# A change to a kernel

A Trainium2 kernel in raw Bass. Each change is traced through the code before it is run; then its result is given, and at the end why.

## The inputs

From the reference program:

~~~python
kernel_name = 'mk_vit_tower_cls_d2_tok_img1024_r4_274b4b'
~~~

The reference program's inputs, by name, type and shape:

~~~text
x: float32 [64, 3, 64, 64]
cls_tok: float32 [1, 1, 256]
L0_tok_W: float32 [768, 256]
L0_attn_Wr: float32 [256, 256]
L0_attn_Wk: float32 [256, 256]
L0_attn_Wv: float32 [256, 256]
L0_attn_Wo: float32 [256, 256]
L0_attn_r_mu: float32 [256]
L0_attn_k_mu: float32 [256]
L0_attn_v_mu: float32 [256]
L0_attn_w: float32 [256]
L0_attn_u: float32 [256]
L0_ffn_gate_w: float32 [1024, 256]
L0_ffn_up_w: float32 [1024, 256]
L0_ffn_down_w: float32 [256, 1024]
L0_ffn_s_in: float32 [1]
L0_ffn_s_in_down: float32 [1]
L1_attn_Wq: float32 [256, 1024]
L1_attn_Wk: float32 [256, 1024]
L1_attn_Wv: float32 [256, 1024]
L1_attn_Wo: float32 [1024, 256]
L1_attn_bo: float32 [256]
L1_ffn_gate_w: float32 [64, 256]
L1_ffn_gate_b: float32 [64]
L1_ffn_w1: float32 [64, 176, 256]
L1_ffn_w2: float32 [64, 256, 176]
L1_ffn_w3: float32 [64, 176, 256]
L1_ffn_ws1: float32 [352, 256]
L1_ffn_ws2: float32 [256, 352]
L1_ffn_ws3: float32 [352, 256]
~~~

## The kernel

This version passes the check below. Parts that the changes do not touch are left out, as marked.

~~~python
from contextlib import ExitStack
import concourse.bass as bass
from concourse import mybir
F32 = mybir.dt.float32
BF16 = mybir.dt.bfloat16
F32R = mybir.dt.float32r
I32 = mybir.dt.int32
U32 = mybir.dt.uint32
ALU = mybir.AluOpType
ACT = mybir.ActivationFunctionType
AX = mybir.AxisListType
RMAX = bass.bass_isa.ReduceOp.max
P = 128
B, T, D = 64, 17, 256
N = B * T
NT = -(-N // P)
DC = D // P
CH = 4
CW = N // CH
CB = B // CH
# ... lines 21 to 37 left out
E, TOPK, CAP = 64, 6, 128
EI = 176
EH = EI // 2
SI = 2 * EI
SIC = [(0, 128), (128, 256), (256, 352)]
SKIP = 8192
EB = 8
LATE = 4
SG = CAP // EB
XW = D + E + E // 2
# ... lines 48 to 54 left out
    return a.broadcast_to(shape)
def need(eng, semaphore, count):
    if not (isinstance(count, int) and count <= 0):
        eng.wait_ge(semaphore, count)
# ... lines 59 to 64 stand in the diff
    def restart(self, at=0):
        self.at = at
    def cut(self, shape, dt=F32):
        n = 1
# ... lines 69 to 81 left out
def build(nc, A, out):
    with ExitStack() as ctx:
        def sem(name):
            return ctx.enter_context(nc.semaphore(name))
# ... lines 86 to 89 left out
        ps = ctx.enter_context(nc.psum_tensor("ps", [P, 8, 512], F32))
# ... lines 91 to 93 left out
        ident = sb("ident", [P, P])
# ... lines 95 to 116 left out
        lay8 = sb("lay8_sb", [P, EB + SG + 1])
# ... lines 118 to 120 left out
        reg1 = Region(early.enter_context(nc.sbuf_tensor("region1", [P, R1W], F32)), R1W)
# ... lines 122 to 198 left out
        w2 = [reg1.cut([EH, 2, D]) for _ in range(4)]
# ... lines 200 to 215 left out
        group = reg2.cut([E, N], BF16)
# ... lines 217 to 219 left out
        code = reg2.cut([P, N])
        best8 = reg2.cut([P, EB])
        wide8 = reg2.cut([P, SG, EB])
        slotf = reg2.cut([P, E])
# ... lines 224 to 226 left out
        xb = [reg2.cut([P, XW]) for _ in range(EB)]
        assert reg2.at <= attn_at
        es = [reg2.cut([P, EI]) for _ in range(2)]
        eh = [reg2.cut([P, EI]) for _ in range(2)]
        xbT = [reg2.cut([P, DC, CAP]) for _ in range(2)]
# ... lines 232 to 259 left out
        spot_e = [nTh[:, 0, :], nTh[:, 1, :], nTl[:, 0, :], nTl[:, 1, :]]
        gate_l = cuts(at_word(R1 + gate_at, DC * E, "gate_low"), 0, [DC, E])
        w2_low = at_word(R1 + w2_at, 4 * 2 * D, "w2_low")
        w2_l = [cuts(w2_low, k * 2 * D, [2, D])[0:EH] for k in range(4)]
        ehT_h, ehT_l = ([cuts(pairs_low, (2 * u + k) * 2 * CAP, [2, CAP])[0:EH] for k in range(2)] for u in range(2))
# ... lines 265 to 268 left out
        w2_h = [cuts(high, k * 2 * D, [2, D])[0:EH] for k in range(2)]
# ... lines 270 to 350 left out
        s_w2 = sems("s_w2", 4)
# ... lines 352 to 360 left out
        s_hsh = sem("s_hsh")
        s_z = sem("s_z")
        s_h4 = sem("s_h4")
# ... lines 364 to 370 stand in the diff
        s_w2l = sem("s_w2l")
# ... lines 372 to 380 stand in the diff
        s_before = sem("s_before")
        s_group = sem("s_group")
        s_rep = sem("s_rep")
        s_val = sem("s_val")
        s_wide = sem("s_wide")
        s_tabps = sem("s_tabps")
        s_tab = sem("s_tab")
        s_slot = sem("s_slot")
        s_back = sems("s_back", NT)
        s_sum = sem("s_sum")
        s_late = sem("s_late")
# ... lines 392 to 394 left out
        def slot_of(table, e):
            return table[:, e:e + 1] if isinstance(e, int) else table[:, bass.ds(e, 1)]
# ... lines 397 to 399 left out
        def tiles(x, a, b):
            return x[:, a:b, :] if b < NT else x[0:rows(a), a, :]
        LN_PARTS = [(0, 6), (6, NT)]
# ... lines 403 to 408 stand in the diff
            return 4 + g % 4 if k == 2 else g % 2
        RKV = [(1, 0), (2, 0), (1, 1), (2, 1), (0, 0), (0, 1)]
        MIXED = {1: 2, 2: 4, 0: 6}
# ... lines 412 to 414 left out
        def _(sp):
# ... lines 416 to 449 left out
            sp.dma_start(lay8[:, :], A["lay8"]).then_inc(s_wo1, 16)
# ... lines 451 to 456 left out
            for e in range(4):
                sp.dma_start(w13[e], A["moe_w13"][e]).then_inc(s_w13[e], 16)
                sp.dma_start(w2[e], A["moe_w2"][e]).then_inc(s_w2[e], 16)
# ... lines 460 to 465 left out
                sp.dma_start(x_rows[t * P:t * P + rows(t), 0:D], xn[0:rows(t), t, :]).then_inc(s_xrow, 16)
            def load13(e, m):
                need(sp, s_eh13, e - 3)
# ... lines 469 to 475 stand in the diff
            sp.dma_start(x_rows[0:(NT - 1) * P, D:XW].rearrange("(t p) d -> p t d", p=P),
                         xpk[:, 0:NT - 1, :]).then_inc(s_xrow, 16)
            sp.dma_start(x_rows[(NT - 1) * P:N, D:XW], xpk[0:rows(NT - 1), NT - 1, :]).then_inc(s_xrow, 16)
# ... lines 479 to 484 left out
            for j in range(4):
                sp.wait_ge(s_add[j], 16 * (E - LATE) // 4)
# ... lines 487 to 495 left out
        def _(pool):
            nc.gpsimd.memset(ident[:, :], 0.0).then_inc(s_const, 1)
# ... lines 498 to 506 left out
            nc.gpsimd.affine_select(out=ident[:, :], in_=ident[:, :], compare_op=ALU.not_equal, fill=1.0, base=0,
# ... lines 508 to 510 left out
            nc.gpsimd.tensor_copy(ident_bf[:, :], ident[:, :]).then_inc(s_ident, 1)
# ... lines 512 to 556 left out
            nc.gpsimd.tensor_tensor(h[:, :, :], h[:, :, :], bc(bo, 1, NT), ALU.add).then_inc(s_hbo, 1)
# ... lines 558 to 568 left out
            for j in range(EB):
                nc.gpsimd.memset(xb[j], 0.0).then_inc(s_xbz, 1)
            pool.wait_ge(s_xbz, 9)
            nc.gpsimd.memset(first[:, :, 0:1], 0.0).then_inc(s_xbz, 1)
            nc.gpsimd.tensor_copy(spread_e, bc(ident[0:E, 0:E], 2, SG)).then_inc(s_xbz, 1)
            nc.gpsimd.iota(code, [[-1, N]], SKIP, 0, allow_small_or_imprecise_dtypes=True).then_inc(s_xbz, 1)
# ... lines 575 to 577 left out
            def gated_shared(k):
# ... lines 579 to 581 left out
                nc.gpsimd.tensor_tensor(hsh[0:m, ic, q * CW:(q + 1) * CW], shg[k % 3][0:m, :], shu[k % 3][0:m, :],
                                        ALU.mult).then_inc(s_hsh, 1)
            for k in range(9):
                gated_shared(k)
            pool.wait_ge(s_xrow, 16 * (NT + 2))
            pool.wait_ge(s_yzero, 16)
            last_token = pool.to_reg(N - 1)
            last_row = pool.to_reg(N * TOPK)
# ... lines 590 to 599 stand in the diff
            def put(e, m8):
                m = m8 % 4
                pool.wait_ge(s_yb, e + 1)
                pool.wait_ge(s_sld, e + 1)
                nc.gpsimd.indirect_dma_start(
# ... lines 605 to 614 stand in the diff
            for e in range(3, 5):
                gather(e, 0, e)
            gated_shared(10)
            gated_shared(11)
            run_steps(pool_step)
        @block.tensor
        def _(pe):
            def ln(k, lo=0, hi=len(groups)):
                pe.wait_ge(s_ident, 2)
                for g in range(lo, hi):
# ... lines 625 to 629 left out
                    for t in range(a, b):
                        for c in range(DC):
                            last = nc.tensor.transpose(
                                ps[:, ln_bank(k, g), c * 256 + (t - a) * P:c * 256 + (t - a) * P + rows(t)],
                                xn[0:rows(t), t, c * P:(c + 1) * P], ident[0:rows(t), 0:rows(t)])
                    last.then_inc(ln_tr[k], 1)
            def product(out, parts_a, parts_b, first, last):
                nc.tensor.matmul(out, parts_a[0], parts_b[0], start=first, stop=False)
                nc.tensor.matmul(out, parts_a[0], parts_b[1], start=False, stop=False)
                return nc.tensor.matmul(out, parts_a[1], parts_b[0], start=False, stop=last)
# ... lines 640 to 661 left out
            def transpose_weight(m):
                pe.wait_ge(s_wq, m + 1)
                for c in range(2):
# ... lines 665 to 667 left out
                    bank = ps[:, k % 2, :].bitcast(BF16)
                    for j in range(8):
                        src = wqb[m][:, j * D + c * P:j * D + (c + 1) * P] if m < 2 else \
# ... lines 671 to 711 left out
            def transpose_tokens(g):
                pe.wait_ge(s_xq, g + 1)
                pe.wait_ge(s_wT, 6 if g == 2 else 4)
                bank = ps[:, min(g, 1), :].bitcast(BF16)
# ... lines 716 to 730 left out
            def transpose_hidden(t):
# ... lines 732 to 734 left out
                bank = ps[:, 6, :].bitcast(BF16)
# ... lines 736 to 767 left out
            def attention(n, j):
# ... lines 769 to 773 left out
                if project:
# ... lines 775 to 797 left out
                    for g in range(4):
# ... lines 799 to 801 left out
                        for t in range(4):
                            mm = nc.tensor.transpose(
                                ps[:, b, t * P:(t + 1) * P],
                                vT[:, 16 * g + 4 * t:16 * g + 4 * t + 4, :].rearrange("p b t -> p (b t)"),
                                ident[:, :])
# ... lines 807 to 837 left out
            def shared(k):
                q, ic = k // 3, k % 3
                a, b = SIC[ic]
                for u in range(2):
                    n = 2 * k + u
                    bank = n % 4 if n < 6 else n % 2
                    if n >= 4:
                        pe.wait_ge(s_sh_ev, n - 3 if n < 6 else n - 1)
                    for c in range(DC):
                        cs = slice(q * CW, (q + 1) * CW)
# ... lines 848 to 861 stand in the diff
                    project(t, HP - 1, HP)
                else:
                    pe.wait_ge(s_h3, t - 3)
# ... lines 865 to 874 left out
            for q in range(CH):
# ... lines 876 to 880 left out
                cs = slice(q * CW, (q + 1) * CW)
                for c in range(DC):
                    mm = product(ps[0:E, 6 + q % 2, 0:CW], (gate_h[:, c, :], gate_l[:, c, :]),
                                 (nTh[:, c, cs], nTl[:, c, cs]), c == 0, c == 1)
                mm.then_inc(s_lq, 1)
            pe.wait_ge(s_lgT, CH)
            logits = ps[:, 4:6, :].rearrange("p a b -> p (a b)")
            nc.tensor.transpose(logits[:, (NT - 1) * E:NT * E], lgT[:, 0:P], ident[0:E, 0:E])
            for t in range(NT):
                mm = nc.tensor.transpose(logits[0:rows(t), t * E:(t + 1) * E], lgT[:, t * P:t * P + rows(t)], ident[0:E, 0:E])
            mm.then_inc(s_logit, 1)
            second_shared(0, 2)
            second_shared(1, 3)
# ... lines 894 to 905 left out
            second_shared(2, 4)
            second_shared(3, 2)
            shared(7)
            def spread_groups(bank, q, c):
# ... lines 910 to 947 stand in the diff
                    pe.wait_ge(s_xbT, n + 1)
                    pe.wait_ge(s_w13[m], 4 * (n - m) + 16)
                    need(pe, s_eh, n - 1)
                    for c in range(DC):
# ... lines 952 to 990 stand in the diff
            pe.wait_ge(s_late, LATE)
            pe.wait_ge(s_ehl, E)
            def late_sums(t, j, more):
                mm = None
                for u in range(2):
                    mm = nc.tensor.matmul(ps[0:rows(t), SUM_BANK[t], 0:D], spot_e[j][:, t * P:t * P + rows(t)],
                                          y_parts[j][:, u, :], start=(j == 0 and u == 0),
                                          stop=(j == LATE - 1 and u == 1 and not more))
                return mm
            def row_sums(t):
                pe.wait_ge(s_back[t], 16)
                for k in range(TOPK):
                    mm = nc.tensor.matmul(ps[0:rows(t), SUM_BANK[t], 0:D], ident[0:rows(t), 0:rows(t)],
                                          picked[t][0:rows(t), k * D:(k + 1) * D], start=False, stop=(k == TOPK - 1))
                mm.then_inc(s_sum, 1)
            for j in range(LATE - 1):
                pe.wait_ge(s_late, LATE + j + 1)
                for t in range(6):
                    late_sums(t, j, t in PE_TILES)
            pe.wait_ge(s_late, 2 * LATE)
            for t in range(6):
                late_sums(t, LATE - 1, t in PE_TILES).then_inc(s_sum, 1)
            for t in range(6, NT):
                if t == NT - 1:
                    pe.wait_ge(s_fin, 1)
                for j in range(LATE):
# ... lines 1017 to 1021 left out
        def _(act):
            def squares(k, lo, hi):
                for t in range(lo, hi):
                    r = slice(0, rows(t))
                    act.wait_ge((s_h0, s_h1, s_h2, s_h3)[k], t + 1)
                    nc.scalar.activation(xn[r, t, :], h[r, t, :], ACT.Square, scale=-float(D), bias=hsum[r, t:t + 1],
# ... lines 1028 to 1034 left out
            def ln(k, lo=0, hi=len(groups)):
                for g in range(lo, hi):
# ... lines 1037 to 1039 left out
                    nc.scalar.activation((nT if k < 2 else nTh)[:, :, a * P:a * P + w],
                                         ps[:, ln_bank(k, g), :].rearrange("p (c n) -> p c n", c=DC)[:, :, 0:w],
                                         ACT.Copy).then_inc(ln_nT[k], 1)
# ... lines 1043 to 1048 left out
            nc.scalar.activation(cls2[:, :], cls_raw[:, :], ACT.Copy).then_inc(s_cls, 1)
# ... lines 1050 to 1078 left out
            for s in (1, 2, 0):
                for c in range(DC):
                    nc.scalar.activation(mix[s][:, c, :].rearrange("p (b t) -> p b t", t=T)[:, :, 1:T],
                                         nT[:, c, :].rearrange("p (b t) -> p b t", t=T)[:, :, 0:T - 1],
                                         ACT.Copy, scale=omu[:, s, c:c + 1]).then_inc(s_shift, 1)
            def move_weight(m):
                for k in (2 * m, 2 * m + 1):
                    act.wait_ge(s_wtr, k + 1)
                    bank = ps[:, k % 2, :].bitcast(BF16)
                    if m < 2:
                        nc.scalar.activation(wT[m][:, k % 2, :], bank, ACT.Copy).then_inc(s_wT, 1)
                    else:
                        nc.scalar.activation(wT[2][:, :, (k % 2) * P:(k % 2 + 1) * P],
                                             bank.rearrange("p (j n) -> p j n", j=IC), ACT.Copy).then_inc(s_wT, 1)
            act.wait_ge(s_scanz, 1)
            n = 0
            for s, o in RKV:
                for q in range(CH):
                    act.wait_ge(s_rkv, n + 1)
                    src = ps[:, 2 + n % 6, 0:CW]
                    cs = slice(q * CW, (q + 1) * CW)
                    if s == 0:
                        nc.scalar.activation(sig[:, o, cs], src, ACT.Sigmoid).then_inc(s_rkv_ev, 1)
# ... lines 1102 to 1107 left out
                    else:
                        nc.scalar.activation(vv[:, o, cs], src, ACT.Copy).then_inc(s_rkv_ev, 1)
# ... lines 1110 to 1117 left out
            def move_tokens(g):
                act.wait_ge(s_xtr, g + 1)
                w = 2 * P + rows(3 * g + 2)
                nc.scalar.activation(xqT[:, :, g * 3 * P:g * 3 * P + w],
                                     ps[:, min(g, 1), :].bitcast(BF16)[:, 0:6 * P].rearrange(
                                         "p (c n) -> p c n", c=DC)[:, :, 0:w], ACT.Copy).then_inc(s_xqT, 1)
# ... lines 1124 to 1132 left out
            def high_part(n, j):
                act.wait_ge(s_wpair[j], 16 * (n // 2 + 1) if isinstance(n, int) else (n - j) * 8 + 16)
                nc.scalar.activation(wpair_h[j], wpair[j], ACT.Copy).then_inc(s_whi, 1)
# ... lines 1136 to 1139 left out
            for n in range(NT + 4):
                if n < NT:
# ... lines 1142 to 1145 left out
                    nc.scalar.activation(gate[n % 2][r, :], ps[r, 2:4, :].rearrange("p a b -> p (a b)"),
                                         ACT.Silu, scale=alp[r, 0:1]).then_inc(s_gate, 1)
# ... lines 1148 to 1153 left out
                if 0 <= n - 3 < NT:
# ... lines 1155 to 1158 left out
                    nc.scalar.activation(hqT[t % 2][:, :, 0:rows(t)],
                                         ps[:, 6, :].bitcast(BF16).rearrange("p (j n) -> p j n", j=IC)[:, :, 0:rows(t)],
                                         ACT.Copy).then_inc(s_hqT, 1)
# ... lines 1162 to 1174 left out
            def move(n, j):
                first = 0 if isinstance(n, int) and n == 0 else 4 * HPF * n - 8
                if not (isinstance(n, int) and n == HP):
                    for k in range(12):
# ... lines 1179 to 1184 left out
                        src = ps[:, q, 0:CW]
                        if k // 4 == 0:
                            nc.scalar.activation(qT[:, CB * q:CB * (q + 1), 0:T], src.rearrange("p (b t) -> p b t", t=T),
                                                 ACT.Copy, scale=0.125).then_inc(s_evac, 1)
# ... lines 1189 to 1194 left out
                        else:
                            nc.scalar.activation(vT[:, CB * q:CB * (q + 1), 0:T], src.rearrange("p (b t) -> p b t", t=T),
                                                 ACT.Copy).then_inc(s_evac, 1)
                    for g in range(4):
                        act.wait_ge(s_fill, first + 13 + g)
                        nc.scalar.activation(vp[j][:, 4 * g:4 * g + 4, :].rearrange("p a b -> p (a b)"), ps[:, g, :],
                                             ACT.Copy).then_inc(s_evac, 1)
                    first += 16
                if not (isinstance(n, int) and n == 0):
                    for g in range(8):
                        act.wait_ge(s_fill, first + 1 + g)
                        for hd in range(2):
# ... lines 1207 to 1210 left out
                            ins = nc.scalar.activation(
                                dst.rearrange("p (k w) -> p k w", k=2),
                                ps[f, g % 4, 0:4 * GW].rearrange("p (k h w) -> p k h w", k=2, h=2)[:, :, hd, :], ACT.Copy)
                        ins.then_inc(s_evac, 1)
            act.wait_ge(s_zero, 3)
            for n in range(HP + 1):
                if n == HP:
                    exponents(n - 1)
                    act.wait_ge(s_moew, 16 * 7)
                    for k in range(2):
                        nc.scalar.activation(shared_h[k], shared_w[k], ACT.Copy)
                    nc.scalar.activation(gate_h, gate_w, ACT.Copy).then_inc(s_whi, 1)
                move(n, n % 2)
            def shared_halves(k):
                m = SIC[k % 3][1] - SIC[k % 3][0]
                if k >= 3:
                    act.wait_ge(s_hsh, k - 2)
                for u, (dst, func) in enumerate(((shg, ACT.Silu), (shu, ACT.Copy))):
                    act.wait_ge(s_sh, 2 * k + u + 1)
                    bank = (2 * k + u) % 4 if k < 3 else u
                    nc.scalar.activation(dst[k % 3][0:m, :], ps[0:m, bank, 0:CW], func).then_inc(s_sh_ev, 1)
# ... lines 1232 to 1242 left out
            for q in range(CH):
                act.wait_ge(s_lq, q + 1)
                nc.scalar.activation(lgT[:, q * CW:(q + 1) * CW], ps[0:E, 6 + q % 2, 0:CW], ACT.Copy).then_inc(s_lgT, 1)
            nc.scalar.activation(gsum[:, 0:1], mhalf[:, 0:1], ACT.Exp)
            act.wait_ge(s_glg, 1)
            nc.scalar.activation(lg, lg, ACT.Exp).then_inc(s_gexp, 1)
            nc.scalar.activation(spare, mhalf[:, 0:1], ACT.Silu)
            for k in range(3, 3 * CH):
# ... lines 1251 to 1285 stand in the diff
            chain = [0]
            def link(ins):
                chain[0] += 1
# ... lines 1289 to 1291 left out
            def add_rows(t, bank, scale, done):
                r = slice(0, rows(t))
                V.scalar_tensor_tensor(out=h[r, t, :], in0=ps[r, bank, 0:D], scalar=scale, in1=h[r, t, :], op0=ALU.mult,
                                       op1=ALU.add, accum_out=hsum[r, t:t + 1]).then_inc(done, 1)
# ... lines 1296 to 1304 left out
            def ln_variance(k, part):
                a, b = LN_PARTS[part]
                dve.wait_ge(s_sq, NT * k + b)
                V.tensor_scalar(veps[:, a:b], hvar[:, a:b], float(D) ** -3, EPS, ALU.mult, ALU.add).then_inc(ln_pow, 1)
            def ln_finish(k, part):
# ... lines 1310 to 1313 left out
                link(V.tensor_scalar(nwt[:, a:b], nwt[:, a:b], -0.5, 1.5, ALU.mult, ALU.add))
# ... lines 1315 to 1317 left out
            def block_scales(am, sc, low, scb, g, twice=False):
                link(V.tensor_scalar(sc[0], am, gs6[:, g:g + 1], 448.0, ALU.mult, ALU.min))
                link(V.tensor_scalar(low, sc[0], 2.0 ** -6, None, ALU.max))
                link(V.scalar_tensor_tensor(out=sc[1], in0=low, scalar=E_MAGIC, in1=sc[0], op0=ALU.mult, op1=ALU.add))
                if twice:
                    link(V.scalar_tensor_tensor(out=scb.rearrange("p (b r) -> p b r", r=2), in0=bc(low, 2, 2), scalar=E_MAGIC,
                                                in1=bc(sc[1], 2, 2), op0=ALU.mult, op1=ALU.subtract))
# ... lines 1325 to 1383 left out
            V.scalar_tensor_tensor(out=cls2[:, :], in0=cls2[:, :].bitcast(F32), scalar=cls_row[:, 1:2], in1=cls_raw[:, :],
                                   op0=ALU.mult, op1=ALU.add).then_inc(s_clsb, 1)
# ... lines 1386 to 1413 left out
            for i, s in enumerate((1, 2, 0)):
                for c in range(DC):
                    dve.wait_ge(s_shift, 2 * i + c + 1)
                    V.scalar_tensor_tensor(out=mix[s][:, c, :], in0=nT[:, c, :], scalar=rvec[:, s, c:c + 1],
                                           in1=mix[s][:, c, :], op0=ALU.mult, op1=ALU.add).then_inc(s_mix, 1)
            dve.wait_ge(s_msk, 4)
            by_t = lambda a: a.rearrange("p (b t) -> p b t", t=T)
            def gated_state(o):
                dve.wait_ge(s_rkv_ev, (5 + o) * CH)
                V.tensor_tensor(vv[:, o, :], sA[o], sig[:, o, :], ALU.mult).then_inc(s_y0, 1)
            for o in range(DC):
                dve.wait_ge(s_d0, 7)
                dve.wait_ge(s_rkv_ev, (2 * o + 1) * CH)
# ... lines 1427 to 1429 left out
                dve.wait_ge(s_rkv_ev, (2 * o + 2) * CH)
# ... lines 1431 to 1487 left out
            def low_part(n, j):
                dve.wait_ge(s_whi, n + 1)
                V.tensor_tensor(wpair_l[j], wpair[j], wpair_h[j].bitcast(F32), ALU.subtract).then_inc(s_wlo, 1)
# ... lines 1491 to 1550 left out
            def low_parts(k, lo, hi):
                for g in range(lo, hi):
# ... lines 1553 to 1555 left out
                    V.tensor_tensor(nTl[:, :, a * P:a * P + w],
                                    ps[:, ln_bank(k, g), :].rearrange("p (c n) -> p c n", c=DC)[:, :, 0:w],
                                    nTh[:, :, a * P:a * P + w].bitcast(F32), ALU.subtract).then_inc(ln_low[k], 1)
            def softmax(n, j):
                for half in range(2):
                    dve.wait_ge(s_qk, 2 * n + half + 1)
                    for hd in range(2):
                        bias = alibi[:, 2 * n + hd, :] if isinstance(n, int) else \
                            alibi[:, bass.ds(2 * n + hd, 1), :].rearrange("p a b -> p (a b)")
                        for q in range(4):
                            r = slice(SLOT * q, SLOT * q + SLOT)
                            s0 = GT * hd + 8 * half
                            last = V.tensor_tensor(
# ... lines 1569 to 1572 left out
                    last.then_inc(s_ext, 1)
# ... lines 1574 to 1577 left out
                V.tensor_tensor(s, s, bc(smx, 2, T), ALU.subtract).then_inc(s_sub, 1)
                dve.wait_ge(s_exp, n + 1)
                V.tensor_reduce(ssum, s, AX.X, ALU.add).then_inc(s_att, 1)
# ... lines 1581 to 1585 left out
                need(dve, s_spread, 4 * n)
# ... lines 1587 to 1597 left out
            for k in range(2):
                V.tensor_tensor(shared_l[k], shared_w[k], shared_h[k].bitcast(F32), ALU.subtract)
            V.tensor_tensor(gate_l, gate_w, gate_h.bitcast(F32), ALU.subtract).then_inc(s_wlo, 1)
# ... lines 1601 to 1609 left out
                    low_parts(3, 0, 2)
            ln_variance(3, 1)
            low_parts(3, 2, 3)
            ln_finish(3, 1)
# ... lines 1614 to 1620 stand in the diff
            prob, nth16 = xpk[:, :, 0:E], xpk.bitcast(BF16)[:, :, 2 * E:3 * E]
            link(V.tensor_reduce(gmx, logits, AX.X, ALU.max))
            V.tensor_tensor(lg, logits, bc(gmx, 2, E), ALU.subtract).then_inc(s_glg, 1)
            shared_sum(0, 2)
            dve.wait_ge(s_gexp, 1)
            link(V.tensor_reduce(gsum, lg, AX.X, ALU.add))
            link(V.reciprocal(gsum, gsum))
            link(V.tensor_tensor(prob, lg, bc(gsum, 2, E), ALU.mult))
            link(V.tensor_tensor(rank, prob, bc(gate_b, 1, NT), ALU.add))
# ... lines 1630 to 1640 left out
            link(V.tensor_tensor_scan(nth.rearrange("p t e -> p (t e)"), first.rearrange("p t e -> p (t e)"),
                                      selb.rearrange("p t e -> p (t e)"), 0.0, ALU.mult, ALU.add))
            V.tensor_copy(nth16, nth).then_inc(s_xpk, 1)
            shared_sum(1, 3)
            dve.wait_ge(s_before, 1)
            link(V.tensor_scalar(group32, ps[0:E, 5:8, :].rearrange("p a b -> p (a b)")[:, 0:N], 256.0 - 0.4375, G_MAGIC,
                                 ALU.add, ALU.add))
            V.tensor_scalar(group, group32, G_MAGIC, None, ALU.subtract).then_inc(s_group, 1)
            def mask_groups(src, a, w):
                V.scalar_tensor_tensor(out=val[:, a:a + w], in0=src, scalar=lay8[:, EB + SG:EB + SG + 1], in1=code[:, a:a + w],
                                       op0=ALU.is_equal, op1=ALU.mult).then_inc(s_val, 1)
            def best_slots(q):
# ... lines 1653 to 1663 stand in the diff
                        dve.wait_ge(s_got[e % 4], 4 * (e - e % 4) + 16)
                dve.wait_ge(s_slot, q + 1)
                V.tensor_scalar(sloti[:, to:to + EB], slotf[:, at:at + EB], 0.0, None, ALU.add).then_inc(s_tab, 1)
            shared_sum(2, 4)
            dve.wait_ge(s_rep, 3)
            mask_groups(ps[:, 5:8, :].rearrange("p a b -> p (a b)")[:, 0:N], 0, N)
            best_slots(0)
            widen_slots(0)
            shared_sum(3, 2)
            keep_slots(0)
            shared_sum(4, 3)
            dve.wait_ge(s_rep, 6)
            mask_groups(ps[:, 5:8, :].rearrange("p a b -> p (a b)")[:, 0:N], 0, N)
            best_slots(1)
            widen_slots(1)
            shared_sum(5, 4)
# ... lines 1680 to 1703 stand in the diff
                    need(dve, s_add[m], 4 * (n - 8 - m) + 16)
                    dve.wait_ge(s_slot, b + 1)
                    V.scalar_tensor_tensor(out=sld[m8], in0=slot_of(slotf, n), scalar=float(TOPK),
                                           in1=slot_of(xb[m8].bitcast(BF16), 2 * (D + E) + n), op0=ALU.mult,
# ... lines 1708 to 1733 stand in the diff
                dve.wait_ge(s_back[t], 16)
                p = picked[t][r, :].rearrange("p (k d) -> p k d", k=TOPK)
                link(V.tensor_tensor(p[:, 0:3, :], p[:, 0:3, :], p[:, 3:6, :], ALU.add))
                link(V.tensor_tensor(p[:, 0, :], p[:, 0, :], p[:, 1, :], ALU.add))
                link(V.tensor_tensor(h[r, t, :], h[r, t, :], p[:, 2, :], ALU.add))
                link(V.tensor_tensor(h[r, t, :], h[r, t, :], p[:, 0, :], ALU.add))
            def add_sums(t):
                r = slice(0, rows(t))
                dve.wait_ge(s_sum, NT + 1 + PE_TILES.index(t) if t in PE_TILES else t + 1)
                V.tensor_tensor(h[r, t, :], ps[r, SUM_BANK[t], 0:D], h[r, t, :], ALU.add).then_inc(s_fin, 1)
# ... lines 1744 to 1758 left out
def kernel(**inputs):
# ... lines 1760 to 1792 left out
    lay |= {
# ... lines 1794 to 1799 left out
        "lay8": np.concatenate([np.repeat(np.eye(8), 16, 0), np.tile(np.eye(16), (8, 1)),
# ... lines 1801 to 1809 left out
~~~

## The check

Each version is built for the chip and then run in the instruction-level simulator with its race detector on. The run must end, and the outputs must be finite and agree with the reference within bounds. A version can fail by a data race, a semaphore race, a deadlock, NaN or inf, wrong values, a read of memory that it has not written, or a refusal by the build. The simulator fills memory that was never written with NaN and refuses most reads of bytes that still belong to an earlier tile. The race detector takes semaphore waits and drains, with what follows from them, as order. Queue order serves between TensorE's matmuls and transposes, except in the row-tile case below; on another engine it does not order a compute instruction's write after an earlier compute instruction's read, whatever the distance. It also counts as data races, when nothing orders them, two engines on one PSUM bank and 32-partition quadrant, reads included; two matmuls from different row tiles of one tiling mode into one bank and quadrant; and two Pool instructions in which different Q7 cores both read or both write the same 16 partitions, the cores being counted from each operand's start partition. A wait on an engine's compute instruction covers its earlier compute instructions. Most reads of SBUF or PSUM bytes last written under another tensor's name are refused, padding included.

## Change 1, to the kernel above

~~~diff
--- before.py
+++ after.py
@@ -59,6 +59,12 @@
 def run_steps(step):
     for n in range(-5, E + 3):
         step(n, n // EB, n % EB)
+def tokens_turned(e):
+    return e + 1
+def hidden_turned(e):
+    return e + 4
+def rows_made(e):
+    return e + 5
 class Region:
     def __init__(self, tile, words):
         self.tile, self.words, self.at = tile, words, 0
@@ -364,7 +370,7 @@
         s_sld = sem("s_sld")
         s_got = sems("s_got", 4)
         s_xbz = sem("s_xbz")
-        s_xtb = sem("s_xtb")
+        s_step = sem("s_step")
         s_xbT = sem("s_xbT")
         s_ehl = sem("s_ehl")
         s_w2h = sem("s_w2h")
@@ -372,9 +378,7 @@
         s_eh13 = sem("s_eh13")
         s_es = sem("s_es")
         s_eh = sem("s_eh")
-        s_ehtr = sem("s_ehtr")
         s_ehT = sem("s_ehT")
-        s_y = sem("s_y")
         s_yb = sem("s_yb")
         s_add = sems("s_add", 4)
         s_xpk = sem("s_xpk")
@@ -403,6 +407,7 @@
         SUM_BANK = [0, 1, 2, 3, 4, 6, 5, 7, 0]
         PE_TILES = (1, 3, 5)
         MIX_BANK = [2, 3, 4, 5, 6, 7, 0, 1, 2]
+        HT_BANK = (4, 1)
         def ln_bank(k, g):
             if k == 3:
                 return (0, 1, 5, 4, 5)[g]
@@ -469,7 +474,7 @@
                 sp.dma_start(w13[m], A["moe_w13"][e] if isinstance(e, int) else
                              A["moe_w13"][bass.ds(e, 1)].rearrange("e p c n -> p (e c) n")).then_inc(s_w13[m], 16)
             def load2(e, m):
-                need(sp, s_y, e - 3)
+                sp.wait_ge(s_step, rows_made(e - 4))
                 sp.dma_start(w2[m], A["moe_w2"][e] if isinstance(e, int) else
                              A["moe_w2"][bass.ds(e, 1)].rearrange("e p c n -> p (e c) n")).then_inc(s_w2[m], 16)
             sp.wait_ge(s_xpk, 1)
@@ -590,10 +595,10 @@
             def gather(e, b, m8):
                 m = m8 % 4
                 at = EB * (b % 2) + m8
-                pool.wait_ge(s_tab, b + 1)
-                need(pool, s_xtb, e - 7)
-                need(pool, s_sld, e - 7)
-                need(pool, s_got[m], 4 * (e - 4 - m) + 16)
+                if m8 == 0:
+                    pool.wait_ge(s_tab, b + 1)
+                if e < EB:
+                    need(pool, s_got[m], 4 * (e - 4 - m) + 16)
                 nc.gpsimd.indirect_dma_start(
                     out=xb[m8], out_offset=None, in_=x_rows, in_offset=bass.IndirectOffsetOnAxis(ap=sloti[:, at:at + 1], axis=0),
                     bounds_check=last_token, oob_is_err=False).then_inc(s_got[m], 16)
@@ -605,10 +610,10 @@
                     out=y_rows, out_offset=bass.IndirectOffsetOnAxis(ap=sld[m8], axis=0), in_=yb[m], in_offset=None,
                     bounds_check=last_row, oob_is_err=False).then_inc(s_add[m], 16)
             def pool_step(n, b, m8):
+                if 0 <= n - 3 < E - LATE:
+                    put(n - 3, (m8 - 3) % EB)
                 if 5 <= n + 5 < E:
                     gather(n + 5, b + (m8 + 5) // EB, (m8 + 5) % EB)
-                if 0 <= n - 3 < E - LATE:
-                    put(n - 3, (m8 - 3) % EB)
             for e in range(3):
                 gather(e, 0, e)
             gated_shared(9)
@@ -848,14 +853,16 @@
                         mm = product(ps[0:b - a, bank, 0:CW], (shared_h[u][:, c, a:b], shared_l[u][:, c, a:b]),
                                      (nTh[:, c, cs], nTl[:, c, cs]), c == 0, c == 1)
                     mm.then_inc(s_sh, 1)
-            def second_shared(t, bank):
-                pe.wait_ge(s_hsh, 3 * -(-min((t + 1) * P, N) // CW))
-                need(pe, s_h4, t - 2)
+            def shared_rows(t, bank):
                 for ic in range(3):
                     w = SIC[ic][1] - SIC[ic][0]
                     mm = nc.tensor.matmul(ps[0:rows(t), bank, 0:D], hsh[0:w, ic, t * P:t * P + rows(t)],
                                           shared_w2[0:w, ic, :], start=(ic == 0), stop=(ic == 2))
-                mm.then_inc(s_z, 1)
+                return mm
+            def second_shared(t, bank):
+                pe.wait_ge(s_hsh, 3 * -(-min((t + 1) * P, N) // CW))
+                need(pe, s_h4, t - 2)
+                shared_rows(t, bank).then_inc(s_z, 1)
             pe.wait_ge(s_evac, 4 * HPF * HP)
             for t in range(NT):
                 if t < 4:
@@ -910,38 +917,50 @@
                 a, w = c * 512, min(512, N - c * 512)
                 e0 = EB * q
                 src = spread_e[:, e0:e0 + EB, :] if isinstance(q, int) else spread_e[:, bass.ds(e0, EB), :]
-                nc.tensor.matmul(ps[:, bank, 0:w], src.rearrange("p e g -> p (e g)"), group[:, a:a + w],
-                                 start=True, stop=True).then_inc(s_rep, 1)
+                return nc.tensor.matmul(ps[:, bank, 0:w], src.rearrange("p e g -> p (e g)"), group[:, a:a + w],
+                                        start=True, stop=True)
             def place_slots(q):
                 pe.wait_ge(s_wide, q + 1)
-                nc.tensor.matmul(ps[:, 6, 0:EB], wide8.rearrange("p g j -> p (g j)"), lay8[:, 0:EB],
-                                 start=True, stop=True).then_inc(s_tabps, 1)
+                return nc.tensor.matmul(ps[:, 6, 0:EB], wide8.rearrange("p g j -> p (g j)"), lay8[:, 0:EB],
+                                        start=True, stop=True)
             pe.wait_ge(s_xbz, 12)
             pe.wait_ge(s_group, 1)
             for c in range(3):
-                spread_groups(5 + c, 0, c)
+                spread_groups(5 + c, 0, c).then_inc(s_rep, 1)
             shared(8)
             shared(9)
-            place_slots(0)
+            place_slots(0).then_inc(s_tabps, 1)
             second_shared(4, 3)
             pe.wait_ge(s_tab, 1)
             for c in range(3):
-                spread_groups(5 + c, 1, c)
+                spread_groups(5 + c, 1, c).then_inc(s_rep, 1)
             second_shared(5, 4)
             shared(10)
-            place_slots(1)
+            place_slots(1).then_inc(s_tabps, 1)
             shared(11)
             pe.wait_ge(s_sh_ev, 6 * CH)
+            def turn_hidden(e, k):
+                pe.wait_ge(s_eh, e + 1)
+                need(pe, s_ehl, e - 1)
+                for c in range(2):
+                    mm = nc.tensor.transpose(ps[0:EH, HT_BANK[k % 2], c * P:(c + 1) * P], eh[k % 2][:, c * EH:(c + 1) * EH],
+                                             ident[:, :])
+                return mm
+            def second_product(e, k):
+                pe.wait_ge(s_ehl, e + 1)
+                pe.wait_ge(s_w2l, 2 * (e + 1))
+                need(pe, s_yb, e - 1)
+                if e < 2:
+                    pe.wait_ge(s_h4, 7 + 2 * e)
+                if e - 1 > E - LATE:
+                    pe.wait_ge(s_late, e - 1 - (E - LATE) + LATE)
+                for c in range(2):
+                    mm = product(ps[:, 5 + 2 * (k % 2), 0:D], (ehT_h[k % 2][:, c, :], ehT_l[k % 2][:, c, :]),
+                                 (w2_h[k % 2][:, c, :], w2_l[k][:, c, :]), c == 0, c == 1)
+                return mm
             def pe_step(n, b, m8):
                 m = m8 % 4
-                if 0 <= n + 1 < E:
-                    e, k = n + 1, (m + 1) % 4
-                    pe.wait_ge(s_got[k], 4 * (e - k) + 16)
-                    need(pe, s_xbT, e - 1)
-                    for c in range(DC):
-                        mm = nc.tensor.transpose(ps[:, k % 2, c * P:(c + 1) * P], xb[(m8 + 1) % EB][:, c * P:(c + 1) * P],
-                                                 ident[:, :])
-                    mm.then_inc(s_xtb, 1)
+                last = None
                 if n == 0:
                     pe.wait_ge(s_h4, 6)
                 if 0 <= n < E:
@@ -952,39 +971,39 @@
                         mm = nc.tensor.matmul(ps[:, 2 + m % 2, 0:2 * EI], xbT[m % 2][:, c, :], w13[m][:, c, :],
                                               start=(c == 0), stop=(c == DC - 1))
                     mm.then_inc(s_eh13, 1)
-                if 0 <= n - 1 < E:
-                    e, k = n - 1, (m - 1) % 4
-                    pe.wait_ge(s_eh, e + 1)
-                    need(pe, s_ehl, e)
-                    for c in range(2):
-                        mm = nc.tensor.transpose(ps[0:EH, 4, c * P:(c + 1) * P], eh[k % 2][:, c * EH:(c + 1) * EH],
-                                                 ident[:, :])
-                    mm.then_inc(s_ehtr, 1)
+                if n == 0:
+                    pe.wait_ge(s_hsh, 3 * CH)
+                    pe.wait_ge(s_slot, 2)
+                    shared_rows(6, 5)
+                    shared_rows(7, 6)
+                if 0 <= n - 1 < E - 1:
+                    last = turn_hidden(n - 1, (m - 1) % 4)
+                if n == 1:
+                    shared_rows(8, 7)
                 if 0 <= n - 2 < E:
-                    e, k = n - 2, (m - 2) % 4
-                    pe.wait_ge(s_ehl, e + 1)
-                    pe.wait_ge(s_w2l, 2 * (e + 1))
-                    need(pe, s_yb, e - 1)
-                    if e - 1 > E - LATE:
-                        pe.wait_ge(s_late, e - 1 - (E - LATE) + LATE)
-                    for c in range(2):
-                        mm = product(ps[:, 5 + 2 * (k % 2), 0:D], (ehT_h[k % 2][:, c, :], ehT_l[k % 2][:, c, :]),
-                                     (w2_h[k % 2][:, c, :], w2_l[k][:, c, :]), c == 0, c == 1)
-                    mm.then_inc(s_y, 1)
-                if m8 < 3 and 0 <= n < E - 2 * EB:
-                    q, c = b + 2, m8
+                    last = second_product(n - 2, (m - 2) % 4)
+                if n == E:
+                    last = turn_hidden(n - 1, (m - 1) % 4)
+                if m8 in (2, 4, 6) and 0 <= n < E - 2 * EB:
+                    q, c = b + 2, m8 // 2 - 1
                     if c:
                         pe.wait_ge(s_val, 3 * q - 4 + c)
                     else:
                         pe.wait_ge(s_tab, q)
+                        if b == 0:
+                            pe.wait_ge(s_h4, 8)
                     spread_groups(6, q, c)
-                if m8 == 3 and 0 <= b < 3:
-                    pe.wait_ge(s_val, 3 * b + 5)
-                    second_shared(6 + b, 6)
-                if m8 == 5 and 0 <= n < E - 2 * EB:
-                    if b < 3:
-                        pe.wait_ge(s_h4, 7 + b)
-                    place_slots(b + 2)
+                if m8 == 0 and EB <= n < E - EB:
+                    place_slots(b + 1)
+                if 0 <= n + 2 < E:
+                    e = n + 2
+                    pe.wait_ge(s_got[e % 4], 4 * (e - e % 4) + 16)
+                    need(pe, s_xbT, e)
+                    for c in range(DC):
+                        last = nc.tensor.transpose(ps[:, 0, c * P:(c + 1) * P], xb[e % EB][:, c * P:(c + 1) * P],
+                                                   ident[:, :])
+                if last is not None:
+                    last.then_inc(s_step, 1)
             run_steps(pe_step)
             pe.wait_ge(s_yb, E)
             pe.wait_ge(s_h4, NT)
@@ -1251,35 +1270,33 @@
                 shared_halves(k)
             def act_step(n, b, m8):
                 m = m8 % 4
-                if 0 <= n - 3 < E:
-                    e, k = n - 3, (m - 3) % 4
-                    act.wait_ge(s_y, e + 1)
+                if 0 <= n < E:
+                    act.wait_ge(s_eh13, n + 1)
+                    need(act, s_eh, n - 1)
+                    nc.scalar.activation(es[m % 2], ps[:, 2 + m % 2, 0:EI], ACT.Silu).then_inc(s_es, 1)
+                if 0 <= n - 1 < E:
+                    e, k = n - 1, (m - 1) % 4
+                    act.wait_ge(s_w2[k], 4 * (e - k) + 16)
+                    if e >= 2:
+                        act.wait_ge(s_step, rows_made(e - 2))
+                    nc.scalar.activation(w2_h[k % 2], w2[k], ACT.Copy).then_inc(s_w2h, 1)
+                    act.wait_ge(s_step, hidden_turned(e))
+                    nc.scalar.activation(ehT_h[k % 2], ps[0:EH, HT_BANK[k % 2], 0:2 * P].rearrange("p (c n) -> p c n", c=2),
+                                         ACT.Copy).then_inc(s_ehT, 1)
+                if 0 <= n + 2 < E:
+                    e, k = n + 2, (m + 2) % 4
+                    act.wait_ge(s_step, tokens_turned(e))
+                    nc.scalar.activation(xbT[k % 2], ps[:, 0, 0:2 * P].rearrange("p (c n) -> p c n", c=DC),
+                                         ACT.Copy).then_inc(s_xbT, 1)
+                if 0 <= n - 2 < E:
+                    e, k = n - 2, (m - 2) % 4
+                    act.wait_ge(s_step, rows_made(e))
                     if e < E - LATE:
                         need(act, s_add[k], 4 * (e - 4 - k) + 16)
                         nc.scalar.activation(yb[k], ps[:, 5 + 2 * (k % 2), 0:D], ACT.Copy).then_inc(s_yb, 1)
                     else:
                         nc.scalar.activation(y_parts[e - E + LATE][:, 0, :], ps[:, 5 + 2 * (k % 2), 0:D],
                                              ACT.Copy).then_inc(s_yb, 1)
-                if 0 <= n + 1 < E:
-                    e, k = n + 1, (m + 1) % 4
-                    act.wait_ge(s_xtb, e + 1)
-                    need(act, s_eh13, e - 1)
-                    nc.scalar.activation(xbT[k % 2], ps[:, k % 2, 0:2 * P].rearrange("p (c n) -> p c n", c=DC),
-                                         ACT.Copy).then_inc(s_xbT, 1)
-                if 0 <= n < E:
-                    act.wait_ge(s_eh13, n + 1)
-                    need(act, s_eh, n - 1)
-                    nc.scalar.activation(es[m % 2], ps[:, 2 + m % 2, 0:EI], ACT.Silu).then_inc(s_es, 1)
-                if 0 <= n - 1 < E:
-                    e, k = n - 1, (m - 1) % 4
-                    act.wait_ge(s_ehtr, e + 1)
-                    need(act, s_y, e - 1)
-                    nc.scalar.activation(ehT_h[k % 2], ps[0:EH, 4, 0:2 * P].rearrange("p (c n) -> p c n", c=2),
-                                         ACT.Copy).then_inc(s_ehT, 1)
-                if 0 <= n < E:
-                    act.wait_ge(s_w2[m], 4 * (n - m) + 16)
-                    need(act, s_y, n - 1)
-                    nc.scalar.activation(w2_h[m % 2], w2[m], ACT.Copy).then_inc(s_w2h, 1)
             run_steps(act_step)
         @block.vector
         def _(dve):
@@ -1614,7 +1631,8 @@
             low_parts(3, 3, len(groups))
             def shared_sum(t, bank):
                 r = slice(0, rows(t))
-                dve.wait_ge(s_z, t + 1)
+                if t < 6:
+                    dve.wait_ge(s_z, t + 1)
                 V.tensor_tensor(h[r, t, :], ps[r, bank, 0:D], h[r, t, :], ALU.add).then_inc(s_h4, 1)
             dve.wait_ge(s_logit, 1)
             logits = ps[:, 4:6, :].rearrange("p a b -> p (a b)")[:, 0:NT * E].rearrange("p (t e) -> p t e", e=E)
@@ -1653,11 +1671,13 @@
                 dve.wait_ge(s_val, q + 1 if q < 2 else 3 * q - 1)
                 link(V.max(best8, val))
             def widen_slots(q):
-                need(dve, s_tabps, q)
+                if q < 2:
+                    need(dve, s_tabps, q)
                 V.tensor_tensor(wide8, bc(best8, 1, SG), bc(lay8[:, EB:EB + SG], 2, EB), ALU.mult).then_inc(s_wide, 1)
             def keep_slots(q):
                 at, to = EB * q, EB * (q % 2)
-                dve.wait_ge(s_tabps, q + 1)
+                if q < 2:
+                    dve.wait_ge(s_tabps, q + 1)
                 V.tensor_scalar(slotf[:, at:at + EB], ps[:, 6, 0:EB], -1.0, float(SKIP), ALU.mult, ALU.add).then_inc(s_slot, 1)
                 for e in range(at - EB - 2, at - EB):
                     if e >= 0:
@@ -1680,24 +1700,10 @@
             keep_slots(1)
             def dve_step(n, b, m8):
                 m = m8 % 4
-                if m8 in (1, 2, 3) and 0 <= n < E - 2 * EB:
-                    q, c = b + 2, m8 - 1
-                    a, w = c * 512, min(512, N - c * 512)
-                    dve.wait_ge(s_rep, 3 * q + c + 1)
-                    mask_groups(ps[:, 6, 0:w], a, w)
-                if 0 <= n - 1 < E:
-                    k = (m - 1) % 4
-                    dve.wait_ge(s_w2h, n)
-                    V.tensor_tensor(w2_l[k][:, 0, :], w2[k][:, 0, :], w2_h[k % 2][:, 0, :].bitcast(F32),
-                                    ALU.subtract).then_inc(s_w2l, 1)
-                if m8 == 4 and 0 <= b < 3:
-                    shared_sum(6 + b, 6)
-                if m8 == 6 and 0 <= n < E - 2 * EB:
-                    keep_slots(b + 2)
                 if 0 <= n < E:
                     dve.wait_ge(s_es, n + 1)
                     dve.wait_ge(s_got[m], 4 * (n - m) + 16)
-                    need(dve, s_ehtr, n - 1)
+                    dve.wait_ge(s_step, hidden_turned(n - 2))
                     V.scalar_tensor_tensor(out=eh[m % 2], in0=es[m % 2], scalar=slot_of(xb[m8], D + n),
                                            in1=ps[:, 2 + m % 2, EI:2 * EI], op0=ALU.mult, op1=ALU.mult).then_inc(s_eh, 1)
                 if 0 <= n < E - LATE:
@@ -1708,26 +1714,38 @@
                                            op1=ALU.add).then_inc(s_sld, 1)
                 if 0 <= n - 1 < E:
                     e, k = n - 1, (m - 1) % 4
+                    dve.wait_ge(s_w2h, n)
+                    for c in range(2):
+                        V.tensor_tensor(w2_l[k][:, c, :], w2[k][:, c, :], w2_h[k % 2][:, c, :].bitcast(F32),
+                                        ALU.subtract).then_inc(s_w2l, 1)
                     dve.wait_ge(s_ehT, e + 1)
-                    need(dve, s_y, e - 1)
-                    V.tensor_tensor(ehT_l[k % 2], ps[0:EH, 4, 0:2 * P].rearrange("p (c n) -> p c n", c=2),
+                    V.tensor_tensor(ehT_l[k % 2], ps[0:EH, HT_BANK[k % 2], 0:2 * P].rearrange("p (c n) -> p c n", c=2),
                                     ehT_h[k % 2].bitcast(F32), ALU.subtract).then_inc(s_ehl, 1)
-                    V.tensor_tensor(w2_l[k][:, 1, :], w2[k][:, 1, :], w2_h[k % 2][:, 1, :].bitcast(F32),
-                                    ALU.subtract).then_inc(s_w2l, 1)
-                if 0 <= n - (E - 2) < LATE:
-                    j = n - (E - 2)
-                    dve.wait_ge(s_tab, E // EB)
-                    V.tensor_scalar(spot_e[j], code, slot_of(slotf, E - LATE + j), float(SKIP), ALU.add,
-                                    ALU.is_equal).then_inc(s_late, 1)
-                if E - LATE <= n - 3 < E:
-                    e, k = n - 3, (m - 3) % 4
+                if E - LATE <= n - 2 < E:
+                    e, k = n - 2, (m - 2) % 4
                     j = e - E + LATE
                     dve.wait_ge(s_yb, e + 1)
                     V.tensor_tensor(y_parts[j][:, 1, :], ps[:, 5 + 2 * (k % 2), 0:D], y_parts[j][:, 0, :].bitcast(F32),
                                     ALU.subtract).then_inc(s_late, 1)
-                if m8 == 4 and 0 <= n < E - 2 * EB:
-                    best_slots(b + 2)
-                    widen_slots(b + 2)
+                if n == 1:
+                    shared_sum(6, 5)
+                    shared_sum(7, 6)
+                if n == 2:
+                    shared_sum(8, 7)
+                if m8 == 1 and EB <= n < E - EB:
+                    keep_slots(b + 1)
+                if m8 in (3, 5, 7) and 0 <= n < E - 2 * EB:
+                    c = m8 // 2 - 1
+                    a, w = c * 512, min(512, N - c * 512)
+                    mask_groups(ps[:, 6, 0:w], a, w)
+                    if c == 2:
+                        best_slots(b + 2)
+                        widen_slots(b + 2)
+                if 0 <= n - (E - EB + 2) < LATE:
+                    j = n - (E - EB + 2)
+                    dve.wait_ge(s_tab, E // EB)
+                    V.tensor_scalar(spot_e[j], code, slot_of(slotf, E - LATE + j), float(SKIP), ALU.add,
+                                    ALU.is_equal).then_inc(s_late, 1)
             run_steps(dve_step)
             def add_rows_of(t):
                 r = slice(0, rows(t))
~~~

### Trace

1. Hunks in order.
- Helpers: `tokens_turned(e)=e+1`, `hidden_turned(e)=e+4`, `rows_made(e)=e+5`.
- `s_xtb`, `s_ehtr`, `s_y` give way to one `s_step`.
- `HT_BANK=(4,1)`.
- `load2` waits on `s_step`.
- `gather` loses the `s_xtb` and `s_sld` waits; `s_tab` only at `m8==0`; `s_got` only for `e<8`. `put` precedes `gather`.
- `shared_rows` split out; `spread_groups`, `place_slots` return the matmul.
- `pe_step` reordered: tokens of `n+2` into bank 0, last; shared rows 6, 7, 8 into banks 5, 6, 7; one `s_step` increment per step.
- `act_step`, `dve_step` reordered; `s_z`, `s_tabps` waits kept for the prologue only; the `s_rep` wait leaves the loop.

2. Count of `s_step`. Step n=-2 transposes token block 0 and increments; every step to n=65 has a `last` (n=62: hidden 61 and product 60; n=63: hidden 62, product 61; n=64: product 62, hidden 63; n=65: product 63). After step n the value is n+3, ending at 68. Tokens e at step e-2: e+1. Hidden e at step e+1: e+4; for e=63, 67. Product e at step e+2: e+5; largest wait is 68. The helpers match. The increment sits on the step's last TensorE instruction, and the Trainium skill (PSUM — Partial Sum Buffer) states matmuls complete in program order. With `s_eh13` also incremented on the w13 matmul: at n=64, 65 that branch is off, and at n≤63 `last` is a later instruction.

3. Bank 0 and `xbT`. PE writes tokens e after `need(pe, s_xbT, e)`, the ACT copy of e-1. ACT copies at step e-2 after `s_step>=e+1`. Its write to `xbT[e%2]` follows PE's read for e-2 at PE step e-2, which precedes the transposes in that step, so the same wait covers it. First use: `pe.wait_ge(s_sh_ev, 6 * CH)` frees banks 0 and 1.

4. Hidden banks. Hidden e goes to bank 4 or 1 after `s_ehl>=e-1`, the DVE read of e-2, itself behind `s_ehT`. For e=0 at step 1, bank 4 was last read by `shared_sum(5, 4)`, covered by `s_h4>=6` at n=0. ACT reads after `s_step>=e+4`, DVE after `s_ehT>=e+1`: no two engines together. `ehT_h`, `w2_h` overwrites follow `rows_made(e-2)`; `ehT_l` inherits it through `s_ehT`. `eh[n%2]` waits `hidden_turned(n-2)=n+2`; for n=0 that is 2, reached at PE step -1.

5. Shared rows. Step 0 writes bank 5 after `s_h4>=6` and `s_slot>=2`; a wait on DVE covers the earlier mask of banks 5:8 and `keep_slots(1)`. DVE reads rows 6, 7 in step 1 after `s_step>=hidden_turned(-1)=3`, PE step 0: covered. Row 8 is written in PE step 1 and read in DVE step 2 after `s_step>=4`. Product 0 (bank 5) waits `s_h4>=7`, product 1 (bank 7) `s_h4>=9`, the first spread `s_h4>=8`. All three banks are released by a printed wait.

6. Bank 6 cycle. PE spreads at n=2, 4, 6; DVE masks at 3, 5, 7 after `s_step>=n+2`, which is PE step n-1. For q=2, c=1 waits `s_val>=3`, c=2 `s_val>=4`; `best_slots(2)` waits 5; q=3 gives 6, 7, 8. `place_slots(2)` at n=8 waits `s_wide>=3`, after the mask of c=2. `keep_slots(2)` at DVE step 9 follows `s_step>=11`, PE step 8. The next spread at n=10 waits `s_tab>=3`. `wide8` rewritten at DVE step 15 follows `s_step>=17`, past step 8. Last: `place_slots(7)` at 48, keep at 49, `s_tab` reaches 8. The `val` rewrite follows `link(V.max(...))`.

7. `gather` overwriting `xb[m8]` (held expert e-8). Gather e runs at Pool step e-5, after `put(e-8)`, which waits `s_yb>=e-7` and `s_sld>=e-7`. `s_sld` covers DVE's reads of `xb` for e-8; `s_yb` follows `rows_made(e-8)`, past PE's transpose. For e=63: `put(55)`, 55<60, present. For e=8: `put(0)` at n=3. The removed waits are replaced.

8. Semaphore race on `s_got`? Gather e shares `s_got[m]` with gather e-4; PE waits `4*(e-4-m)+16` at PE step e-6. Gather e is issued after `s_yb>=e-7`, ACT's copy after `s_step>=e-3`, which is PE step e-6, whose increment is on the transposes behind that very wait. So gather e-4 has landed before e starts. For e=8: `s_step>=5`, step 2, tokens 4. For e=4..7 the `need` remains. The margin is zero but the chain closes.

9. `s_tab` and `sloti`. Gather 8 waits `s_tab>=2`; gathers 9..15 follow on the same sequencer. Gather 16 at Pool step 11 waits `s_tab>=3`. `keep_slots(2)` rewrites `sloti[:,0:8]`, read by gathers 0..7. It waits for gathers 6, 7 directly (`range(at-EB-2, at-EB)` gives 6, 7), and `s_step>=11` covers PE's waits up to token 10. Deadlock? `keep_slots(2)` at DVE step 9 needs PE step 8, token 10, gather 10, `put(2)`, `s_yb>=3`: ACT step 4. Gather 16 is needed at PE step 14. No cycle.

10. Deadlock inside a step. PE step n: w13 needs `s_xbT>=n+1` (ACT step n-2), `s_eh>=n-1`; hidden n-1 needs `s_eh>=n` (DVE step n-1, needing `s_es>=n`, first in ACT step n-1, and `s_step>=n+1`); product n-2 needs `s_ehl>=n-1` (DVE step n-1, needing `s_ehT>=n-1`, ACT step n-1 after `s_step>=n+2`, PE step n-1); `s_yb>=n-3` (ACT step n-2); `s_xbT>=n+2` (ACT step n-1, after `s_step>=n+2`). ACT step n-1's `yb` copy waits `s_add` for `put(n-7)`, Pool step n-4, behind gather n. Every need points to an earlier step. Token n+2 needs gather n+2, after `put(n-6)`. `load2(e)` needs PE step e-2 and ACT needs it at step e+1; the order of `load13`/`load2` on SP is left out. The `s_w13` demand at step e needs only `s_eh13>=e-3`.

11. `w2[m]` reload follows product e-4, which waited `s_w2l>=2(e-3)`, covering DVE's and ACT's reads. `s_w2` gains no second DMA in flight for the same reason. `w2_l[k]` rewrite follows `s_w2h`, behind `rows_made(e-2)`.

12. Late experts. `spot_e[0..3]` at DVE steps 58..61 give `s_late` 1..4; low parts for e=60..63 at steps 62..65 give 5..8. Product 62 waits 5, product 63 waits 6: the bank's previous DVE read. At n=64 product 62 precedes hidden 63; `s_late>=5` comes at DVE step 62. `spot_e` overwrites `nTh`/`nTl`, last read by PE in the prologue, long covered. `slotf` columns 60..63 come from `keep_slots(7)`, with `s_tab>=8`. DVE's read of the product bank follows `s_yb`.

13. Banks 2/3 and `es`: the waits on `s_eh13`, `s_eh`, `s_es` are unchanged in value. `shared_sum` writes of `h` for tiles 6..8 lie earlier than before; `s_hsh>=12` precedes the matmuls, and Pool's `gated_shared(10)`, `(11)` sit behind gathers needing only `s_tab>=1`.

14. No certain fault emerged. The riskiest access is the gather without its `s_got` wait, closed by `pool.wait_ge(s_yb, e + 1)` in `put` through `rows_made`. A pass is expected; residual risk lies in left-out lines such as the SP load order.

Verdict before the run: it passes the check (chance of passing: 82 in 100).

### Result

The version passed the check. It also gave the right result on a Trainium2 chip.

## Why change 1 passed

A near version failed with a data race:

~~~text
RaceCondition: Single-core race (core 0)
WRITE(region1) without proper synchronization with prior op READ(w2_low) which is PE instruction #1751, but this WRITE is only synchronized with PE instructions through #1747. The current op is SDMA packets on HWDGE queue of SP (qSPDynamicHW) engines 0,1,2,3,4,5,6,7,8,9,10 (#60 on engine 0).
Prior Instruction I-3057 :  PE Matmult out=[dt.float32@ps_set+2560:[[4096, 128], [1, 256]]] in=[dt.float32r@w2_low_set:[[2048, 88], [1, 256]], dt.float32r@pairs_low_set:[[1536, 88], [1, 128]]] start_tensor_calc=False stop_tensor_calc=False tile_size=(128, 128) tile_position=(0, 0) 
[cut]
~~~

From that version to this one:

~~~diff
--- before.py
+++ after.py
@@ -475,5 +475,5 @@
                              A["moe_w13"][bass.ds(e, 1)].rearrange("e p c n -> p (e c) n")).then_inc(s_w13[m], 16)
             def load2(e, m):
-                need(sp, s_w2l, 2 * (e - 3))
+                sp.wait_ge(s_step, rows_made(e - 4))
                 sp.dma_start(w2[m], A["moe_w2"][e] if isinstance(e, int) else
                              A["moe_w2"][bass.ds(e, 1)].rearrange("e p c n -> p (e c) n")).then_inc(s_w2[m], 16)
~~~

The weakest place is the reload of `w2[m]` in `load2`. `w2_low = at_word(R1 + w2_at, 4 * 2 * D, "w2_low")` lays `w2_l[k]` inside `region1`. The definition of `w2_at` is left out, but the message confirms the overlap with the DMA's destination. The last reader of the slot is therefore TensorE, in `product(..., (w2_h[k % 2][:, c, :], w2_l[k][:, c, :]), ...)`, and not DVE.

The deciding rule comes from the code and the message: the reload must wait on the slot's last reader. `sp.wait_ge(s_step, rows_made(e - 4))` does so. For e=4 it asks for 5, the increment that ends PE step 2 and comes after product 0. The kernel above had this order through `need(sp, s_y, e - 3)`.

The near version waited `need(sp, s_w2l, 2 * (e - 3))`, which is 2 for e=4. That covers DVE's two subtractions, which write `w2_l` before the product reads it, and not the product. The message fits: WRITE(region1) from SP's queue on 11 engines (88 partitions), against READ(w2_low) by I-3057, a matmul into `ps_set+2560`, bank 5. The write was ordered through PE #1747, and the read is #1751. The pair is likely expert 4's load against product 0. The near version on a chip: not run.

The trace in hindsight. One clause is false: step 13 says the gathers ahead of `gated_shared(10)` need only `s_tab>=1`, but gather 4 also waits for `s_got[0]>=16`; gather 0 meets that wait, so the step's conclusion stands. Step 2 decided it: `s_step` reads n+3 after PE step n, so `rows_made(e - 4)` is met at step e-2, after product e-4. Step 11 stated that order but counted only "DVE's and ACT's reads"; it missed that `w2_l` overlaps the reloaded slot and that TensorE reads it last, so its reason alone would also have cleared the near version. Step 14 ranked the gather riskiest; the near run points at `load2`. Step 10 rested on the left-out order of `load13` and `load2`; the run ending settles that doubt. The pass bears out the zero-margin chain of step 8.

To carry over. When the wait before a DMA reload of a rotating weight slot changes, list every name laid over those bytes, such as `w2_low` over `region1`, and check that the wait covers the last reader under any of them.
